# A change to a kernel

A Trainium2 kernel in raw Bass for eight cores. Each change is traced through the code before it is run; then its result is given, and at the end why.

## The inputs

The reference program's inputs, by name, type and shape, before any split over the cores:

~~~text
L0_attn_x: float32 [4, 2048, 2048]
L0_attn_Wq: float32 [2048, 1024]
L0_attn_Wk: float32 [2048, 1024]
L0_attn_Wkg1: float32 [2048, 16]
L0_attn_Wkg2: float32 [16, 1024]
L0_attn_bkg2: float32 [1024]
L0_attn_Wv: float32 [2048, 2048]
L0_attn_Wg: float32 [2048, 2048]
L0_attn_bg: float32 [2048]
L0_attn_Wo: float32 [2048, 2048]
L0_ffn_w_gate: float32 [8192, 2048]
L0_ffn_w_up: float32 [8192, 2048]
L0_ffn_w_down: float32 [2048, 8192]
~~~

## The kernel

This version passes the check below. Parts that the changes do not touch are left out, as marked.

~~~python
import contextlib
import numpy as np
import concourse.bass as bass
import concourse.mybir as mybir
from concourse.bass_utils import run_bass_kernel_spmd
F32 = mybir.dt.float32
BF16 = mybir.dt.bfloat16
FP16 = mybir.dt.float16
FP8 = mybir.dt.float8e4
I8T = mybir.dt.int8
AF = mybir.ActivationFunctionType
OP = mybir.AluOpType
AX = mybir.AxisListType
D = 2048
H = 8
DV = 256
CH = 128
TOK = 1024
NCH = TOK // CH
# ... lines 20 to 31 left out
    return np.ascontiguousarray(h, np.float32)
def tile_cols(w, m=128):
    di, no = w.shape
    t = w.reshape(di // 128, 128, no // m, m).transpose(2, 1, 0, 3)
    return np.ascontiguousarray(t.reshape(no // m * 128, di // 128 * m))
HS = 0.125
# ... lines 38 to 44 stand in the diff
    def __call__(self, instr, sem=None):
        sem = self.sem if sem is None else sem
        self.n[sem.name] = self.n.get(sem.name, 0) + 1
        self.last = (sem, self.n[sem.name])
        instr.then_inc(sem, 1)
        return self.last
# ... lines 51 to 66 left out
STEPS_GU = gate_up_order()
# ... lines 68 to 83 left out
        self.i, self.slot, self.what, self.step = i, i % RING, what, step
# ... lines 85 to 91 left out
def entry_table():
# ... lines 93 to 119 left out
    for eng in SUMS_ATT:
        add_sum(eng, (0, 1, 2))
    pe, dma, nd, sd = 0.0, 0.0, 0, None
    for s, (kind, oc, grps) in enumerate(STEPS_GU):
# ... lines 124 to 129 left out
        while n < len(grps) and s >= NS - 2:
# ... lines 131 to 133 left out
            elif sums_left["d"] and not sums_left["u"] and dma + JOB <= pe:
# ... lines 135 to 137 left out
            elif sd and not sums_left["d"] and s > sd + 3 and dma + JOB + COPY <= pe:
# ... lines 139 to 165 left out
ENTS, ENT_AT, JOBS = entry_table()
SUMS, FJOBS = JOBS[:len(SUMS_ATT)], JOBS[len(SUMS_ATT):]
def sums_done(kind, eng):
    return max([j.count for j in JOBS if j.entry is None and j.eng == eng and
# ... lines 170 to 259 left out
    return (u // 4, u % 4) if u < 8 else (2 + u % 2, (u - 8) // 2)
RU, B4, n_ru, n_b4 = {}, {}, 0, 0
for d in range(5):
    for c in range(NCH):
        us = [("v", d, c)] + ([("s", d, 0), ("s", d, 1)] if c == 1 else []) if d < 4 else []
        for u in us + ([("g", d - 1, c)] if d else []):
# ... lines 266 to 273 stand in the diff
    B4[("o", h, vh)] = n_b4
    n_b4 += 1
def pj(g, j):
    return 15 - j if g else j
def build():
    nc = bass.Bass("TRN2", target_bir_lowering=False)
    din = lambda name, shape: nc.dram_tensor(name, shape, F32, kind="ExternalInput").ap()
# ... lines 281 to 283 left out
    wk = din("wk", [2 * 128, 16 * 512])
# ... lines 285 to 295 left out
    c_f = din("c_f", [128, 272])
# ... lines 297 to 301 left out
    RA = lambda name, shape, dt: top.enter_context(nc.sbuf_tensor(name, shape, dt))
    SEM = lambda name: top.enter_context(nc.semaphore(name))
    hi_t = RA("hi_t", [128, 384], FP16)
    cf_t = RA("cf_t", [128, 272], F32)
# ... lines 306 to 313 left out
    rstdo = RA("rstdo", [128, 2 * NCH], F32)
# ... lines 315 to 326 left out
    idf_t, ones_t, bg_c = cf_t[:, 0:128], cf_t[:, 128:256], cf_t[:, 256:272]
# ... lines 328 to 332 left out
    KB = 1024
    O_X, O_R, O_P0, O_K, O_Q0, O_Q1 = 0, 32 * KB, 64 * KB, 96 * KB, 128 * KB, 144 * KB
    O_W, O_M = 160 * KB, 184 * KB
    assert BASE + O_M + 20 * KB <= nc.sbuf_usable_end
    def AT(name, shape, dt, off):
        return nc.alloc_sbuf_tensor_at(name, shape, dt, offset=BASE + off)
    P2 = [AT("P2_0", [128, 64, 512], FP16, O_P0), AT("P2_1", [128, 64, 512], FP16, O_X)]
    x_res = AT("x_res", [128, NCH, D], BF16, O_X)
    xq = [AT(f"xq{g}", [128, 16, 512], BF16, (O_Q0, O_Q1)[g]) for g in range(2)]
    wfb = [AT(f"wfb{i}", [128, D], F32, off) for i, off in enumerate(
        [O_W + 8 * KB * i for i in range(3)] + [O_X + 8 * KB * i for i in range(4)] + [O_M + 8 * KB])]
    tq = [AT(f"tq{i}", [128, 16, 128], FP8, O_M + 2 * KB * ((i - 2) % RING + (4 if i < 2 else 0)))
          for i in range(RING)]
    sig_scr = [AT(f"sig_scr{i}", [128, 512], FP16, O_M + (8 + i) * KB) for i in range(4)]
    bc_g = [AT(f"bc_g{i}", [128, 512], F32, O_M + (12 + 2 * i) * KB) for i in range(2)]
    wk_t = AT("wk_t", [128, 16, 1024], BF16, O_X)
    xT = AT("xT", [128, 16, 1024], BF16, O_R)
    Z = AT("Z", [128, H, 16, 128], BF16, O_P0)
    UL = AT("UL", [128, 256], FP16, O_P0)
    xh_pre = AT("xh_pre", [128, NCH, D], BF16, O_K)
    kp = AT("kp", [128, NCH, 1024], BF16, O_Q0)
    bk_tmp = AT("bk_tmp", [65, 1024], F32, O_Q0)
# ... lines 355 to 361 stand in the diff
    wkg1_t = AT("wkg1_t", [128, 16, 16], BF16, O_M + 18 * KB + 512)
    im_t = AT("im_t", [128, 256], BF16, O_M + 19 * KB)
    dl = AT("dl", [128, H * NCH], F32, O_M + 19 * KB + 512)
    bso = AT("bso", [128, 2 * NCH, 6], F32, O_M + 18 * KB)
    mvo = AT("mvo", [128, 2 * NCH, 2], F32, O_M + 18 * KB + 512)
    idb_t, mask_t = im_t[:, 0:128], im_t[:, 128:256]
    kq = AT("kq", [128, H, NCH, 2, CH], BF16, O_K)
    o_h = AT("o_h", [128, H, NCH, DV], FP16, O_K)
    wq_s = [AT(f"wq_s{i}", [128, 16, 128], BF16, O_Q0 + 4 * KB * i) for i in range(4)]
    gkln = AT("gkln", [128, 1024], FP16, O_Q1)
    gkc = AT("gkc", [128, NCH, CH], F32, O_Q1 + 2 * KB)
    e1 = AT("e1", [128, 1024], BF16, O_Q1 + 6 * KB)
    e3 = AT("e3", [128, 1024], BF16, O_Q1 + 8 * KB)
    rmask = AT("rmask", [128, NCH, CH], FP16, O_Q1 + 10 * KB)
    wv_s = [AT(f"wv_s{i}", [128, 16, 2 * DV], BF16, off)
            for i, off in enumerate((O_X, O_Q0 + 4 * KB, O_P0, O_X))]
    wg_s = [AT(f"wg_s{i}", [128, 16, DV], BF16, O_X + 16 * KB + 8 * KB * i) for i in range(2)]
    P_T = [AT(f"P_T{g}", [128, 16, 512], BF16, (O_Q0, O_Q1)[g]) for g in range(2)]
    v_p = AT("v_p", [128, NCH, 2 * DV], BF16, O_M)
    ketm = AT("ketm", [128, 2, 2, 2, CH], BF16, O_M + 8 * KB)
    amT = AT("amT", [128, 2, 2, 2, CH], BF16, O_M + 10 * KB)
    T_s = [AT(f"T_s{i}", [128, 2, DV], F32, O_M + (12 + 2 * i) * KB) for i in range(2)]
    S_b = [AT(f"S_b{i}", [128, 2, DV], BF16, O_M + (16 + i) * KB) for i in range(2)]
    wo_s = [AT(f"wo_s{b}", [128, 16, 512], BF16, O_P0 + 16 * KB * b) for b in (1, 0, 2, 3)]
    a_t = [AT(f"a_t{c}", [128, D], FP16, O_M + 4 * KB * c) for c in range(CPG)]
    ps = [top.enter_context(nc.psum_tensor(f"ps{i}", [128, 512], F32)) for i in range(8)]
    psb = [t[:].bitcast(BF16) for t in ps]
    psh = [t[:].bitcast(FP16) for t in ps]
# ... lines 390 to 392 left out
    SLOTS = [xT_q + xh, xT_q + xh] + [
        [quad(P2[g], q) for q in range(16)] + [quad(xq[g], q).bitcast(FP16) for q in range(4)]
        for g in range(2)]
    XQ_DST = [[quad(xq[g], q) for q in range(4)] for g in range(2)] + [
        [SLOTS[2 + g][XF[2 + g].idx[q]].bitcast(BF16) for q in range(16)] for g in range(2)]
    y_t = [[SLOTS[2 + g][XF[2 + g].free[c]] for c in range(CPG)] for g in range(2)]
    late = [SLOTS[2][XF[2].idx[q]] for q in range(16)]
    x1_t = [[late[g * 4 + c].bitcast(BF16) for c in range(CPG)] for g in range(2)]
    out_t = [[late[8 + 2 * c + h].bitcast(F32) for h in range(2)] for c in range(CPG)]
# ... lines 402 to 414 stand in the diff
    s_wq = [SEM(f"wq_loaded{i}") for i in range(4)]
    s_qm, s_qe, s_ked = SEM("q_mm"), SEM("q_decayed"), SEM("k_decayed")
    s_wv, s_wg = [SEM(f"wv_loaded{i}") for i in range(4)], [SEM(f"wg_loaded{i}") for i in range(2)]
    s_rm, s_re = SEM("proj_mm"), SEM("proj_evacuated")
    s_sig2 = SEM("gate_sigmoid")
    s_b4, s_b4e = SEM("bank4_mm"), SEM("bank4_copied")
    s_am, s_amk = SEM("a_mm"), SEM("a_masked")
    s_kv, s_tu, s_sb = SEM("kv_mm"), SEM("state_updated"), SEM("state_bf")
# ... lines 423 to 428 left out
    s_wab, s_wav = SEM("weight_abs"), SEM("weight_abs_vector")
# ... lines 430 to 467 left out
            return tern_d[i * 128:(i + 1) * 128, :]
        r = 2 * i + "gu".index(kind)
        return tern_gu[r * 128:(r + 1) * 128, :]
    def int8_tile(x, i):
        buf = SLOTS[x.n][x.A[i % 4 // 2]].bitcast(I8T)
# ... lines 473 to 478 stand in the diff
        c = x_chunk(n)
        return t1p[n % 2][0:16, :] if n < 8 else t1o[0:16, c * 128:(c + 1) * 128]
    def tensor_program(t):
        t.wait_ge(s_cst[0], 16 * 5)
        t.wait_ge(s_set, 2)
        def x_transposes(n):
            t.wait_ge(s_lx, n + 1)
            for half in range(2):
                u = 2 * n + half
                if u >= 2:
                    t.wait_ge(s_xte, u - 1)
                for i in range(8):
                    j = half * 8 + i
                    mm = t.transpose(out=psb[4 + half][:, i * 128:(i + 1) * 128],
                                     in_=xhat_dst(n)[:, j * 128:(j + 1) * 128], identity=idb_t)
                mm.then_inc(s_xtp, 1)
        def gate1(n):
            c = x_chunk(n)
            t.wait_ge(s_xte, 2 * n + 2)
            if n >= 1:
                t.wait_ge(s_t1c, n)
            for j in range(16):
                mm = t.matmul(out=ps[7][0:16, 0:128], lhsT=wkg1_t[:, j, :],
                              rhs=xT[:, j, c * 128:(c + 1) * 128], start=(j == 0), stop=(j == 15))
            mm.then_inc(s_t1m, 1)
# ... lines 504 to 511 left out
        def suffix(n, half):
            w = 2 * n + half
            t.wait_ge(s_gk, w + 1)
            t.matmul(out=ps[2 + half][:, 0:512], lhsT=UL[:, 0:128],
                     rhs=gk[n % 2][:, half * 512:(half + 1) * 512], start=(n == 0), stop=True,
                     skip_group_check=True).then_inc(s_um, 1)
        def suffix_rest(n, half):
            w = 2 * n + half
            t.wait_ge(s_dec, w + 1)
            t.matmul(out=ps[2 + half][:, 0:512], lhsT=UL[:, 128:256],
# ... lines 522 to 567 stand in the diff
                t.wait_ge(s_t1c, 16)
            else:
                t.wait_ge(s_gkl, h)
            for half in range(2):
                mm = t.matmul(out=ps[4 + half][:, 0:512], lhsT=wkg2_t[:, h * 128:(h + 1) * 128],
# ... lines 573 to 575 left out
        for m in range(16):
            h, half = m // 2, m % 2
            t.wait_ge(s_ke, m - 3) if m >= 4 else t.wait_ge(s_ze, 29 + m)
            for j in range(16):
                mm = t.matmul(out=ps[m % 4][:, 0:512], lhsT=wk_t[:, j, h * 128:(h + 1) * 128],
# ... lines 581 to 597 left out
        def bank_free(r):
            if r >= 3:
                t.wait_ge(s_re, r - 2)
            elif r == 0:
# ... lines 602 to 632 left out
        def block(e, r):
            n, b = 4 * e + r, B4[("k", e, r)]
            t.wait_ge(s_ked, 2 * e + 2)
            if n == 0:
                t.wait_ge(s_gkl, H)
            t.wait_ge(s_b4e, b)
# ... lines 639 to 645 left out
                for hh in range(2):
                    mm = t.matmul(out=ps[3][:, (2 * i + hh) * 128:(2 * i + hh + 1) * 128],
                                  lhsT=kq[:, 2 * e + hh, 2 * r + i, 0, :],
                                  rhs=kq[:, 2 * e + hh, 2 * r + i, 1, :], start=True, stop=True)
            mm.then_inc(s_am, 1)
# ... lines 651 to 659 stand in the diff
            n, r = 8 * e + c, 4 * e + c // 2
            t.wait_ge(s_re, RU[("v", e, c)] + 1)
            if c < 7:
                if 7 * e + c >= 1:
                    t.wait_ge(s_tu, 2 * (7 * e + c))
                t.wait_ge(s_b4e, B4[("k", e, c // 2)] + 1)
# ... lines 666 to 682 left out
        for d in range(5):
            e, f = d - 1, d - 2
            for c in range(NCH):
                if e >= 0 and not (d == 4 and c == 7):
                    chunk(e, c)
                if d < 4:
                    values(d, c)
                    if c == 1:
                        state0(d, 0)
# ... lines 692 to 701 stand in the diff
                    gates(e, c)
        def wo_part(G, u, js):
            cb, ci = wo_order(G, u)
            for j in js:
                mm = t.matmul(out=ps[u % 4][:, 0:512],
# ... lines 707 to 713 left out
            t.wait_ge(s_we, 16 * G + u - 3)
            wo_part(G, u, range(16))
        t.wait_ge(s_re, n_ru)
        t.wait_ge(s_amk, 16)
        t.wait_ge(s_b4e, B4[("o", 5, 1)] + 1)
# ... lines 719 to 724 stand in the diff
        t.wait_ge(s_b4e, n_b4)
        for ci in range(CPG):
            wo_part(0, ci, range(12, 16))
        def weight_sums(n):
            t.wait_ge(s_sr, n + 1)
            t.wait_ge(s_oe, 4 * NCH) if n == 0 else t.wait_ge(s_bcc, 4 if n == 1 or DOWN_FIRST else 5)
            t.matmul(out=ps[7][:, 0:1], lhsT=ones_t, rhs=sred[:, 0:1], start=True,
                     stop=True).then_inc(s_sm, 1)
        bank16 = psh[4:7]
        max16, bank7 = psh[7], ps[7]
        def prep_transposes(x, c):
            t.wait_ge(s_xh, x.n * CPG + c + 1)
            if x.n == 0 and c == 0:
                t.wait_ge(s_b4e, n_b4)
                t.wait_ge(s_tu, 7 * H)
                t.wait_ge(s_oe, 4 * NCH)
# ... lines 741 to 836 left out
        for step in range(WO0 + 4, 0):
            beside(step)
            wo_unit(step >= WO1, step - (WO1 if step >= WO1 else WO0))
        for step in range(NSTEP):
# ... lines 841 to 845 left out
    def vector_program(v):
        own = Own(v, own_v)
# ... lines 848 to 852 left out
        def x_stats(n):
            v.wait_ge(s_xin[n % 2], 16 * (n // 2 + 1))
            if n >= 1:
                own.wait()
            for i in range(4):
                own(v.bn_stats(out=bst[:, 0, 6 * i:6 * i + 6],
                               in_=xin[n % 2][:, i * 512:(i + 1) * 512]))
            own.wait()
            if n >= 2:
                v.wait_ge(s_lx, n - 1)
            own(v.bn_aggr(out=mvx[:, n % 2, :], in_=bst[:, 0, :]), s_lv)
        def x_norm(n):
            v.wait_ge(s_lr, n + 1)
            if n >= 10:
                v.wait_ge(s_xtp, 2 * (n - 1))
            v.tensor_scalar(out=xhat_dst(n), in0=xin[n % 2][:], scalar1=mvx[:, n % 2, 0:1],
                            scalar2=rstdx[:, n % 2:n % 2 + 1], op0=OP.subtract,
                            op1=OP.mult).then_inc(s_lx, 1)
        def t1_copy(n):
            v.wait_ge(s_t1m, n + 1)
            if 2 <= n < 8:
                v.wait_ge(s_zm, 2 * (n - 1))
# ... lines 875 to 884 stand in the diff
                job_loaded(v, j)
                own(v.tensor_reduce(out=scol[:, j.col:j.col + 1], in_=wfb[j.slot][:], axis=AX.X,
                                    op=OP.add, apply_absolute_value=True), s_wav)
        x_stats(0)
        x_norm(0)
        v.wait_ge(s_cst[0], 16 * 5)
# ... lines 891 to 915 stand in the diff
        own(v.memset(rmask[:, :, 0:1], 0.0))
        own.wait()
        def decay_scan(h):
            v.wait_ge(s_gkl, h + 1)
            if h >= 1:
                v.wait_ge(s_e, h)
            v.tensor_tensor_scan(out=gkc[:].rearrange("p c f -> p (c f)"),
                                 data0=rmask[:].rearrange("p c f -> p (c f)"), data1=gkln[:],
                                 initial=0.0, op0=OP.mult, op1=OP.add).then_inc(s_sc, 1)
        decay_scan(0)
        for h in range(H):
# ... lines 927 to 929 left out
            for half in range(2):
                m = 2 * h + half
                v.wait_ge(s_qm, m + 1)
                v.tensor_tensor(out=kq[:, h, 4 * half:4 * half + 4, 1, :],
# ... lines 934 to 936 left out
                                op=OP.mult).then_inc(s_qe, 1)
            v.wait_ge(s_ke, 2 * h + 2)
            v.tensor_tensor(out=kq[:, h, :, 0, :], in0=kq[:, h, :, 0, :],
                            in1=e3[:].rearrange("p (c f) -> p c f", c=NCH),
                            op=OP.mult).then_inc(s_ked, 1)
# ... lines 942 to 951 left out
        def gates(e, n):
            r, h, oc, half = RU[("g", e, n)], 2 * e + n // 4, n // 2 % 2, n % 2
            dst = P_T[half][:, pj(half, 2 * h + oc), :]
            v.wait_ge(s_sig2, 8 * e + n + 1)
            v.scalar_tensor_tensor(out=dst, in0=ps[r % 3][:, 0:512],
                                   scalar=bg_c[:, 2 * h + oc:2 * h + oc + 1], in1=dst, op0=OP.add,
                                   op1=OP.mult).then_inc(s_re, 1)
        def block(e, r):
            n = 4 * e + r
            v.wait_ge(s_b4, B4[("k", e, r)] + 1)
            v.tensor_copy(out=ketm[:, n % 2].rearrange("p c h f -> p (c h f)"),
                          in_=psb[4][:, 0:512]).then_inc(s_b4e, 1)
            v.wait_ge(s_am, n + 1)
            v.tensor_tensor(out=amT[:, n % 2].rearrange("p c h f -> p (c h) f"),
                            in0=ps[3][:, 0:512].rearrange("p (c f) -> p c f", c=4),
                            in1=mask_t[:, None, :].to_broadcast([128, 4, CH]),
                            op=OP.mult).then_inc(s_amk, 1)
        def state_bf(e, c):
# ... lines 970 to 974 left out
            for hh in range(2):
                own.need(tok_T.get((e % 2, hh)))
                src, dst, col = T_s[e % 2][:, hh, :], S_b[n % 2][:, hh, :], 8 * (2 * e + hh) + c - 1
                if c == 0:
                    i = v.tensor_copy(out=dst, in_=src)
                else:
                    i = v.tensor_scalar(out=dst, in0=src, scalar1=dl[:, col:col + 1], scalar2=None,
                                        op0=OP.mult, op1=OP.bypass)
                tok_S[e % 2, hh] = own(i, s_sb)
        def state(e, c):
            v.wait_ge(s_kv, 7 * e + c + 1)
            for hh in range(2):
# ... lines 987 to 990 left out
                else:
                    i = v.scalar_tensor_tensor(out=T, in0=T, scalar=dl[:, col:col + 1], in1=kv,
                                               op0=OP.mult, op1=OP.add)
                tok_T[e % 2, hh] = own(i, s_tu)
        def o_stats(e, c):
            v.wait_ge(s_oe, 8 * e + c + 1)
            for hh in range(2):
                own(v.bn_stats(out=bso[:, 2 * c + hh, :], in_=o_h[:, 2 * e + hh, c, :]))
        def o_aggr(e):
            own.wait()
            if e >= 1:
# ... lines 1002 to 1010 stand in the diff
                own(i, s_on if n == 2 * NCH - 1 else None)
        def gate_o(h, vh):
            v.wait_ge(s_b4, B4[("o", h, vh)] + 1)
# ... lines 1014 to 1020 stand in the diff
            for c in range(NCH):
                if e >= 0 and c < 7:
                    state(e, c)
                    state_bf(e, c + 1)
                if d < 4:
                    values(d, c)
                    if c == 1:
                        state0(d, 0)
# ... lines 1029 to 1038 stand in the diff
                    o_stats(f, 7)
                    o_aggr(f)
                if e >= 0:
# ... lines 1042 to 1052 stand in the diff
        def wo_stats(G, u):
            cb, ci = wo_order(G, u)
            v.wait_ge(s_we, 16 * G + u + 1)
            a = a_t[ci % 2 if G else ci]
            own(v.bn_stats(out=bstw[:, ci, 6 * cb:6 * cb + 6], in_=a[:, cb * 512:(cb + 1) * 512]))
            if cb == 3:
                own.wait()
                own(v.bn_aggr(out=mvw[:, ci, :], in_=bstw[:, ci, :]), s_av)
        def x1_sum(G, ci):
            a = a_t[ci % 2 if G else ci]
            v.wait_ge(s_ar, 4 * G + ci + 1)
            tok = own(v.tensor_scalar(out=a[:], in0=a[:], scalar1=mvw[:, ci, 0:1],
                                      scalar2=rstdw[:, ci:ci + 1], op0=OP.subtract, op1=OP.mult))
# ... lines 1066 to 1076 left out
        def weight_scales(n):
            col = slice(n, n + 1)
            v.wait_ge(s_sm, n + 1)
            own(v.tensor_scalar(out=s_col[:, col], in0=ps[7][:, 0:1], scalar1=1.0 / (D * I8),
                                scalar2=EPS, op0=OP.mult, op1=OP.max))
            own.wait()
            own(v.tensor_scalar(out=s127[:, col], in0=s_col[:, col], scalar1=1.0 / 127.0,
                                scalar2=None, op0=OP.mult, op1=OP.bypass))
            own(v.reciprocal(out=is_col[:, col], in_=s_col[:, col]), s_sc2)
        weight_sums(0)
        bank7, max16 = ps[7], psh[7]
        written = [{} for _ in XF]
        scaled = [None] * len(XF)
        def clamp(e):
            v.wait_ge(s_wsc, e.job.count)
            wait_slot(v, e)
            if e.i == 2:
                v.wait_ge(s_x1, NCH)
# ... lines 1095 to 1103 left out
        def xhat(x, c):
# ... lines 1105 to 1107 left out
            v.tensor_scalar(out=xh[c], in0=x_res[:, x.n * CPG + c, :], scalar1=mv[:, c, 0:1],
                            scalar2=rstd[:, c:c + 1], op0=OP.subtract,
                            op1=OP.mult).then_inc(s_xh, 1)
# ... lines 1111 to 1135 left out
        def diag(x, i, col):
            d = SLOTS[x.n][x.M if i else x.spare].bitcast(F32)[:, 512:1024]
            own.wait()
            for c in range(CPG):
                own(v.tensor_scalar(out=d[:, c * 128:(c + 1) * 128], in0=idf_t,
                                    scalar1=col[:, c:c + 1], scalar2=None, op0=OP.mult,
                                    op1=OP.bypass), s_dg if c == CPG - 1 else None)
        def columns(x):
# ... lines 1144 to 1148 left out
            if x.n < 2:
                own(v.tensor_scalar(out=am1[g][:], in0=amx[:], scalar1=CW2 / HS, scalar2=EPS,
                                    op0=OP.mult, op1=OP.max))
# ... lines 1152 to 1154 left out
                own(v.tensor_scalar(out=kcol[:], in0=kcol[:], scalar1=127.0 * CW2 / HS, scalar2=None,
                                    op0=OP.mult, op1=OP.bypass))
                diag(x, 0, kcol)
                own(v.tensor_scalar(out=gcol[:], in0=am1[g][:], scalar1=s127[:, 0:1], scalar2=None,
                                    op0=OP.mult, op1=OP.bypass))
                diag(x, 1, gcol)
            else:
                own(v.tensor_tensor(out=amx[:], in0=amx[:], in1=am1[g][:], op=OP.mult))
                own.wait()
                own(v.tensor_scalar(out=gcol[:], in0=amx[:], scalar1=CW8 / HS, scalar2=EPS,
                                    op0=OP.mult, op1=OP.max))
# ... lines 1166 to 1168 left out
                own(v.tensor_tensor(out=kcol[:], in0=kcol[:], in1=am1[g][:], op=OP.mult))
                own.wait()
                own(v.tensor_scalar(out=kcol[:], in0=kcol[:], scalar1=127.0 * CW8 / HS, scalar2=None,
                                    op0=OP.mult, op1=OP.bypass))
                diag(x, 0, kcol)
                own(v.tensor_scalar(out=deq8[g][:], in0=gcol[:], scalar1=s127[:, 2:3], scalar2=None,
                                    op0=OP.mult, op1=OP.bypass))
        def bcast_copy(x, i):
            v.wait_ge(s_bc, x.b_bc + i + 1)
            dst = bc_g[x.n][:] if i else SLOTS[x.n][x.spare].bitcast(F32)[:, 0:512]
            tok = own(v.tensor_copy(out=dst, in_=bank7[:, 0:512]), s_bcc)
            if i == 0:
                scaled[x.n] = tok
        def quantise(x, i):
# ... lines 1183 to 1187 left out
            v.tensor_tensor(out=int8_tile(x, i).rearrange("p (j f) -> p j f", j=4),
                            in0=S[x.idx[i]].rearrange("p (j f) -> p j f", j=4),
                            in1=k.unsqueeze(1).to_broadcast([128, 4, 512]),
                            op=OP.mult).then_inc(s_q8, 1)
# ... lines 1192 to 1200 left out
        def final_sum(g, c):
            v.wait_ge(s_fr, g + 1)
            tok = own(v.tensor_scalar(out=y_t[g][c], in0=y_t[g][c], scalar1=mv[:, c, 0:1],
                                      scalar2=rstd[:, c:c + 1], op0=OP.subtract, op1=OP.mult))
# ... lines 1205 to 1240 left out
        def silu(keep):
            while len(pending) > keep:
# ... lines 1243 to 1245 left out
                silu_at[0] = own(v.tensor_tensor(out=P, in0=P, in1=sig_scr[n % 4][:], op=OP.mult), s_sg)
        silu_at, n_gate = [None], [0]
        def gate_up(step):
            kind, oc, _ = STEPS_GU[step]
            if step == FIRST_C:
                v.wait_ge(s_x1s, 16)
                for slot in range(3, 7):
                    wait_job(v, [j for j in JOBS if j.slot == slot][-1])
            if step in (FIRST_UP, NGU - 1):
                silu(0)
            for k, g in UNITS[step]:
                P = P2[g][:, oc, :]
                v.wait_ge(s_gu, k + 1)
                if kind == "g":
                    tok = own(v.tensor_tensor(out=P, in0=ps[k % 4][:, 0:512], in1=bc_g[g][:],
                                              op=OP.mult), s_gue)
# ... lines 1262 to 1264 left out
                else:
                    own.need(silu_at[0])
                    own(v.scalar_tensor_tensor(out=P, in0=ps[k % 4][:, 0:512], scalar=s127[:, 1:2],
                                               in1=P, op0=OP.mult, op1=OP.mult), s_gue)
        for step in range(WO0, 0):
# ... lines 1270 to 1275 left out
            wo_stats(int(step >= WO1), step - (WO1 if step >= WO1 else WO0))
        for step in range(NSTEP):
# ... lines 1278 to 1297 left out
    def scalar_program(s):
        own = Own(s, own_a)
        s.wait_ge(s_set, 1)
        sums = iter([j for j in SUMS if j.eng == "a"])
        def weight_abs(j):
            job_loaded(s, j)
            w = wfb[j.slot][:]
            s.activation(out=w, in_=w, func=AF.Abs,
                         accum_out=scol[:, j.col:j.col + 1]).then_inc(s_wab, 1)
        def sum_some(n):
            for _, j in zip(range(n), sums):
                weight_abs(j)
        def x_rstd(n):
            s.wait_ge(s_lv, n + 1)
            if n >= 2:
                s.wait_ge(s_lx, n - 1)
            own(s.activation(out=rstdx[:, n % 2:n % 2 + 1], in_=mvx[:, n % 2, 1:2], func=AF.Ln,
                             bias=EPS))
            own.wait()
            own(s.activation(out=rstdx[:, n % 2:n % 2 + 1], in_=rstdx[:, n % 2:n % 2 + 1],
                             func=AF.Exp, scale=-0.5), s_lr)
        def x_transposed(n):
            c = x_chunk(n)
# ... lines 1321 to 1327 stand in the diff
        def gate_ln(n, half):
            w = 2 * n + half
            s.wait_ge(s_zm, w + 1)
            own(s.activation(out=ps[6][:, 0:512], in_=ps[6][:, 0:512], func=AF.Exp, scale=-1.0))
            own.wait()
            if n >= 2:
                s.wait_ge(s_lm, 2 * (n - 1))
            s.activation(out=gk[n % 2][:, half * 512:(half + 1) * 512], in_=ps[6][:, 0:512],
                         func=AF.Ln, bias=1.0).then_inc(s_gk, 1)
# ... lines 1337 to 1374 stand in the diff
            if h == 0:
                s.wait_ge(s_lx, 16)
            else:
                s.wait_ge(s_sc, h)
            for half in range(2):
                own(s.activation(out=ps[4 + half][:, 0:512], in_=ps[4 + half][:, 0:512],
                                 func=AF.Exp, scale=-1.0))
# ... lines 1382 to 1386 left out
        def decays(h):
# ... lines 1388 to 1391 left out
            own(s.activation(out=e1[:], in_=flat, func=AF.Exp, scale=-1.0 / 16.0))
            own(s.activation(out=e3[:], in_=flat, func=AF.Exp, scale=1.0 / 16.0, bias=-LN16))
            s.activation(out=dl[:, 8 * h:8 * h + 8], in_=gkc[:, :, CH - 1], func=AF.Exp,
                         scale=-1.0 / 16.0).then_inc(s_e, 1)
        for m in range(16):
            h, half = m // 2, m % 2
            s.wait_ge(s_km, m + 1)
            s.activation(out=kq[:, h, 4 * half:4 * half + 4, 0, :],
                         in_=ps[m % 4][:, 0:512].rearrange("p (c f) -> p c f", c=4),
                         func=AF.Copy).then_inc(s_ke, 1)
# ... lines 1402 to 1404 left out
            elif m % 2 and m > 1:
                sum_some(1)
        for h in range(H):
            if h < 7:
                gate_own(h + 1)
            sum_some(1)
            if h < 7:
                decays(h + 1)
        def o_copy(e, c):
            n = 8 * e + c
            s.wait_ge(s_om, n + 1)
            s.activation(out=o_h[:, 2 * e:2 * e + 2, c, :],
                         in_=ps[6 + n % 2][:, 0:512].rearrange("p (h f) -> p h f", h=2),
                         func=AF.Copy).then_inc(s_oe, 1)
        def gate_sig(e, n):
            r, h, oc, half = RU[("g", e, n)], 2 * e + n // 4, n // 2 % 2, n % 2
            s.wait_ge(s_rm, r + 1)
            if e == 0 and n == 0:
                s.wait_ge(s_ked, H)
# ... lines 1424 to 1426 left out
        def o_rstd(e):
# ... lines 1428 to 1430 left out
            own(s.activation(out=rstdo[:], in_=rstdo[:], func=AF.Exp, scale=-0.5), s_or)
        for d in range(5):
            e, f = d - 1, d - 2
            for c in range(NCH):
                if e >= 0 and not (d == 4 and c == 7):
                    o_copy(e, c)
                if f >= 0 and c == 1:
                    o_rstd(f)
                if d == 4 and c == 6:
# ... lines 1440 to 1446 stand in the diff
            s.wait_ge(s_wm, 16 * G + u + 1)
            if G and cb == 0:
                s.wait_ge(s_x1, (1, 2, CPG + 1, CPG + 2)[ci])
            s.activation(out=a_t[ci % 2 if G else ci][:, cb * 512:(cb + 1) * 512],
                         in_=ps[u % 4][:, 0:512], func=AF.Copy).then_inc(s_we, 1)
            if cb == 3:
                wo_rstd(4 * G + ci)
        def wo_rstd(n):
# ... lines 1455 to 1458 left out
            own(s.activation(out=rstdw[:, col], in_=rstdw[:, col], func=AF.Exp, scale=-0.5), s_ar)
        bank16 = psh[4:7]
        def scale(j):
# ... lines 1462 to 1465 left out
            s.activation(out=w.bitcast(I8T)[:, 0:D], in_=w, func=AF.Copy,
                         scale=is_col[:, m:m + 1]).then_inc(s_wsc, 1)
        def inv_std(sem):
            own(s.activation(out=rstd[:], in_=mv[:, :, 1], func=AF.Ln, bias=EPS))
            own.wait()
            own(s.activation(out=rstd[:], in_=rstd[:], func=AF.Exp, scale=-0.5), sem)
        def prep_rstd(x, c):
# ... lines 1473 to 1477 left out
            own(s.activation(out=rstd[:, c:c + 1], in_=rstd[:, c:c + 1], func=AF.Exp, scale=-0.5), s_pr)
        def transposed(x, c):
            for half in range(2):
                u = x.n * 24 + 2 * c + half
                s.wait_ge(s_hb, u + 1)
                s.activation(out=P2[1][:, 48 + half * 8:56 + half * 8, c * 128:(c + 1) * 128],
                             in_=bank16[u % 3].rearrange("p (j f) -> p j f", j=8),
                             func=AF.Copy).then_inc(s_hbe, 1)
        def hadamard_out(x, q):
            for jo in range(4):
                u = x.b_hb + 4 * q + jo
                s.wait_ge(s_hb, u + 1)
                s.activation(out=SLOTS[x.n][x.out[q]][:, jo * 512:(jo + 1) * 512],
                             in_=ps[4 + u % 3][:, 0:512], func=AF.Copy).then_inc(s_hbe, 1)
# ... lines 1492 to 1497 left out
        def widen(x, i):
            s.wait_ge(s_q8, x.b_q + i + 1)
            s.activation(out=XQ_DST[x.n][i], in_=int8_tile(x, i), func=AF.Copy).then_inc(s_xq, 1)
# ... lines 1501 to 1516 left out
                    if x.t_qc[i] == step:
                        widen(x, i)
        for step in range(WO0, 0):
            if step == -7:
                for j in jobs_of_step(-1):
# ... lines 1522 to 1528 stand in the diff
        for step in range(NSTEP):
            for j in jobs_of_step(step):
                scale(j) if j.entry else weight_abs(j)
            beside_first(step)
            if step < NGU:
# ... lines 1534 to 1541 left out
            else:
                d = step - NGU
                g, cb = d // 64, d // 16 % 4
                if d % 16 == 15:
                    for tok in range(CPG):
                        s.wait_ge(s_dnb, d // 16 * 4 + tok + 1)
                        s.activation(out=y_t[g][tok][:, cb * 512:(cb + 1) * 512],
                                     in_=ps[tok][:, 0:512], func=AF.Copy,
# ... lines 1550 to 1555 left out
        inv_std(s_fr)
    def gpsimd_program(p):
        p.dma_start(out=im_t[:], in_=c_bf).then_inc(s_cst[0], 16)
        p.dma_start(out=hi_t[:], in_=c_hf[:, 0:384]).then_inc(s_cst[0], 16)
        p.dma_start(out=wkg1_t[:], in_=wkg1.rearrange("p (j c) -> p j c", j=16)
# ... lines 1561 to 1571 stand in the diff
            p.dma_start(out=wq_s[h % 4][:], in_=wq[h * 128:(h + 1) * 128, :].rearrange(
                "p (j c) -> p j c", j=16)).then_inc(s_wq[h % 4], 16)
        def load_wv(d):
            p.dma_start(out=wv_s[d][:], in_=wv[d * 128:(d + 1) * 128, :].rearrange(
                "p (j c) -> p j c", j=16)).then_inc(s_wv[d], 16)
# ... lines 1577 to 1595 left out
        p.wait_ge(s_ked, H)
# ... lines 1597 to 1621 left out
        p.wait_ge(s_x1, NCH)
# ... lines 1623 to 1644 left out
    def sync_program(y):
        def load_x(n):
            c = x_chunk(n)
            if n >= 2:
                y.wait_ge(s_lx, n - 1)
            src = x_pre if n < 8 else x_own
            y.dma_start(out=xin[n % 2][:], in_=src[c * 128:(c + 1) * 128, :]
                        ).then_inc(s_xin[n % 2], 16)
        src = {"g": wgt, "u": wut, "d": wdt}
        seen = set()
        def load_job(j):
            if j.prev:
                wait_job(y, j.prev)
            if j.slot not in seen and 3 <= j.slot < 7:
                y.wait_ge(s_x1s, 16)
                y.wait_ge(s_xh, 8)
            if j.slot not in seen and j.slot == 7:
                y.wait_ge(s_gue, NUNIT)
                y.wait_ge(s_sg, 2 * 64)
            seen.add(j.slot)
# ... lines 1665 to 1685 stand in the diff
        for e in ENTS:
            if e.of is not None:
                wait_slot(y, e)
                y.wait_ge(s_st[e.of.slot], 16 * e.of.nstore)
                y.dma_start(out=tq[e.slot][:].rearrange("p j c -> p (j c)"), in_=copy_of(e.what)
                            ).then_inc(s_tl[e.slot], 16)
            while njob < len(JOBS) and JOBS[njob].pos <= e.i:
                load_job(JOBS[njob])
                njob += 1
# ... lines 1695 to 1703 left out
def stage_shared(inp):
# ... lines 1705 to 1708 left out
    after = (jj > ii).astype(np.float32)
# ... lines 1710 to 1714 left out
    return dict(
        wq=tile_cols(f(inp["L0_attn_Wq"])),
        wk=tile_cols(f(inp["L0_attn_Wk"]), 512),
# ... lines 1718 to 1731 left out
        c_f=np.concatenate([eye, np.ones((128, 128), np.float32),
# ... lines 1733 to 1750 left out
        seq, half = c // 2, c % 2
# ... lines 1752 to 1758 left out
        seq, half = c // 2, c % 2
        out[seq, half * TOK:(half + 1) * TOK, :] = res.results[c]["y"]
    return out
~~~

## The check

Each version is built for the chip and then run in the instruction-level simulator with its race detector on. The run must end, and the outputs must be finite and agree with the reference within bounds. A version can fail by a data race, a semaphore race, a deadlock, NaN or inf, wrong values, a read of memory that it has not written, or a refusal by the build. The simulator fills memory that was never written with NaN and refuses most reads of bytes that still belong to an earlier tile.

## Change 1, to the kernel above

~~~diff
--- before.py
+++ after.py
@@ -38,7 +38,7 @@
 WO0, WO1 = -32, -16
 NS = 32
 RING = 6
-SUMS_ATT = "av" * 8 + "vav" * 8 + "a" * 56
+SUMS_ATT = "av" * 5 + "vav" * 6 + "a" * (6 + 8 + 40 + 6)
 class Own:
     def __init__(self, h, sem):
         self.h, self.sem, self.n, self.last, self.met = h, sem, {}, None, {}
@@ -266,8 +266,8 @@
             RU[u] = n_ru
             n_ru += 1
         bs = [("k", d - 1, c // 2 + 1)] if d and c in (0, 2, 4) else []
-        bs += [("o", 2 * (d - 2) + (c - 2) // 2, c % 2)] if d >= 2 and 2 <= c <= 5 else []
-        for b in bs + ([("k", d, 0)] if d < 4 and c == 6 else []):
+        bs += [("k", d, 0)] if d < 4 and c == 6 else []
+        for b in bs + ([("o", 2 * (d - 2) + (c - 4) // 2, c % 2)] if d >= 2 and c >= 4 else []):
             B4[b] = n_b4
             n_b4 += 1
 for h, vh in ((6, 0), (6, 1), (7, 0), (7, 1)):
@@ -355,7 +355,8 @@
     xin = [AT(f"xin{i}", [128, D], F32, O_Q1 + 8 * KB * i) for i in range(2)]
     xho = [AT(f"xho{i}", [128, D], BF16, O_M + 4 * KB * i) for i in range(2)]
     gk = [AT(f"gk{i}", [128, 1024], FP16, O_M + (8 + 2 * i) * KB) for i in range(2)]
-    dec = [AT(f"dec{i}", [128, 512], BF16, O_M + (12 + i) * KB) for i in range(2)]
+    dec = [AT(f"dec{i}", [128, 512], BF16, O_P0 + (1 + i) * KB) for i in range(5)]
+    wk_f = [AT(f"wk_f{i}", [128, 4, 512], F32, O_P0 + 8 * KB * (i + 1)) for i in range(3)]
     t1o = AT("t1o", [65, 1024], BF16, O_M + 14 * KB)
     wkg2_t = AT("wkg2_t", [65, 1024], BF16, O_M + 16 * KB)
     t1p = [AT(f"t1p{i}", [65, 128], BF16, O_M + 18 * KB + 256 * i) for i in range(2)]
@@ -402,13 +403,13 @@
     own_v, own_a = SEM("own_vector"), SEM("own_scalar")
     s_cst, s_set = [SEM(f"consts{i}") for i in range(2)], SEM("setup_vector")
     s_xin = [SEM(f"x_loaded{i}") for i in range(2)]
-    s_wk = [SEM(f"wk_loaded{i}") for i in range(2)]
+    s_wkf, s_wk = [SEM(f"wk_loaded{i}") for i in range(3)], [SEM(f"wk_cast{i}") for i in range(2)]
     s_lv, s_lr, s_lx = SEM("ln_var"), SEM("ln_rstd"), SEM("ln_done")
     s_xtp, s_xte = SEM("x_transposed"), SEM("x_transposed_copied")
     s_t1m, s_t1c = SEM("t1_mm"), SEM("t1_copied")
     s_zm, s_gk = SEM("gk_mm"), SEM("gk_ready")
     s_um, s_dec, s_lm = SEM("suffix_mm"), SEM("decay_ready"), SEM("suffix_added")
-    s_kp, s_kpe = SEM("kpre_mm"), SEM("kpre_ready")
+    s_kp, s_kpe = [SEM(f"kpre_mm{i}") for i in range(2)], [SEM(f"kpre_ready{i}") for i in range(2)]
     s_zz, s_ze = SEM("state_xk_mm"), SEM("state_xk_copied")
     s_km, s_ke = SEM("k_mm"), SEM("k_copied")
     s_zo, s_gkl, s_sc, s_e = SEM("gk_own_mm"), SEM("gk_own_ln"), SEM("gk_scanned"), SEM("decays_ready")
@@ -473,6 +474,12 @@
         return buf[:, i % 2 * D:(i % 2 + 1) * D]
     def x_chunk(n):
         return 7 - n % 8
+    def dec_of(n, half):
+        return dec[2 + n % 3 if half else n % 2]
+    def cast_wk(op, h, i):
+        h.wait_ge(s_wkf[i % 3], 16 * (i // 3 + 1))
+        op(out=wk_t[:, i % 4 * 4:i % 4 * 4 + 4, i // 4 * 512:i // 4 * 512 + 512], in_=wk_f[i % 3][:]
+           ).then_inc(s_wk[i % 2], 1)
     def xhat_dst(n):
         return xh_pre[:, x_chunk(n), :] if n < 8 else xho[n % 2][:]
     def t1_dst(n):
@@ -522,46 +529,60 @@
                      rhs=gk[n % 2][:, half * 512:(half + 1) * 512], start=False, stop=True,
                      skip_group_check=True).then_inc(s_lm, 1)
         def k_prefix(n, half):
-            w, c = 2 * n + half, x_chunk(n)
+            c = x_chunk(n)
             if n == 0:
-                t.wait_ge(s_wk[half], 16 * 4)
-            if w >= 2:
-                t.wait_ge(s_kpe, w - 1)
+                t.wait_ge(s_wk[0], 2 * half + 2)
+                t.wait_ge(s_wk[1], 2 * half + 2)
+            if n >= 1:
+                t.wait_ge(s_kpe[half], n)
             for j in range(16):
                 mm = t.matmul(out=ps[half][:, 0:512], lhsT=xT[:, j, c * 128:(c + 1) * 128],
                               rhs=wk_t[:, j, half * 512:(half + 1) * 512], start=(j == 0),
                               stop=(j == 15))
-            mm.then_inc(s_kp, 1)
+            mm.then_inc(s_kp[half], 1)
         x_transposes(0)
         gate1(0)
+        x_transposes(1)
         gate2(0, 0)
+        gate1(1)
         gate2(0, 1)
+        suffix(0, 0)
+        suffix(0, 1)
         for n in range(8):
-            x_transposes(n + 1)
-            for half in range(2):
-                suffix(n, half)
-            k_prefix(n, 0)
-            gate1(n + 1)
-            k_prefix(n, 1)
+            x_transposes(n + 2)
             if n < 7:
                 gate2(n + 1, 0)
-                for half in range(2):
-                    suffix_rest(n, half)
+            k_prefix(n, 0)
+            if n < 7:
+                suffix_rest(n, 0)
+                suffix_rest(n, 1)
                 gate2(n + 1, 1)
-        t.wait_ge(s_kpe, 16)
+            gate1(n + 2)
+            if n >= 3:
+                k_prefix(n - 3, 1)
+            if n < 7:
+                suffix(n + 1, 0)
+                suffix(n + 1, 1)
+        for n in range(5, 8):
+            k_prefix(n, 1)
+        t.wait_ge(s_kpe[0], 8)
         t.wait_ge(s_dec, 16)
         for q in range(32):
             half, j = q // 16, q % 16
+            if q == 16:
+                t.wait_ge(s_kpe[1], 8)
             if q >= 4:
                 t.wait_ge(s_ze, q - 3)
+            elif q == 1:
+                t.wait_ge(s_kpe[1], 8)
             for c in range(NCH):
                 mm = t.matmul(out=ps[q % 4][:, 0:512], lhsT=xh_pre[:, c, j * 128:(j + 1) * 128],
                               rhs=kp[:, c, half * 512:(half + 1) * 512], start=(c == 0),
                               stop=(c == NCH - 1))
             mm.then_inc(s_zz, 1)
-            if q % 4 == 1 and q // 4 < 7:
-                x_transposes(9 + q // 4)
-            if q % 4 == 3 and q // 4 < 7:
+            if q % 4 == 1 and q // 4 < 6:
+                x_transposes(10 + q // 4)
+            if q % 4 == 0 and 1 <= q // 4 < 7:
                 gate1(9 + q // 4)
         def gate_own(h):
             if h == 0:
@@ -651,9 +672,9 @@
         def o_transposes(h, vh):
             b = B4[("o", h, vh)]
             t.wait_ge(s_on, h // 2 + 1)
-            t.wait_ge(s_b4e, b)
+            t.wait_ge(s_b4e, b - (h == 6 and vh == 1 or h == 7))
             for c in range(NCH):
-                mm = t.transpose(out=psh[4][:, c * 128:(c + 1) * 128],
+                mm = t.transpose(out=psh[4 + (h >= 6 and vh)][:, c * 128:(c + 1) * 128],
                                  in_=o_h[:, h, c, vh * 128:(vh + 1) * 128], identity=idh_t)
             mm.then_inc(s_b4, 1)
         def chunk(e, c):
@@ -692,10 +713,10 @@
                         state0(d, 1)
                 if e >= 0 and c in (0, 2, 4):
                     block(e, c // 2 + 1)
-                if f >= 0 and 2 <= c <= 5:
-                    o_transposes(2 * f + (c - 2) // 2, c % 2)
                 if d < 4 and c == 6:
                     block(d, 0)
+                if f >= 0 and c >= 4:
+                    o_transposes(2 * f + (c - 4) // 2, c % 2)
                 if e >= 0:
                     if d == 4 and c == 6:
                         chunk(e, 7)
@@ -719,6 +740,7 @@
         t.wait_ge(s_wo[0], 16)
         for ci in range(CPG):
             wo_part(0, ci, range(12))
+        t.wait_ge(s_tu, 7 * H)
         for h in (6, 7):
             o_transposes(h, 0)
             o_transposes(h, 1)
@@ -875,10 +897,10 @@
             v.tensor_copy(out=t1_dst(n), in_=ps[7][0:16, 0:128]).then_inc(s_t1c, 1)
         def k_decay(n, half):
             w, c = 2 * n + half, x_chunk(n)
-            v.wait_ge(s_kp, w + 1)
+            v.wait_ge(s_kp[half], n + 1)
             v.wait_ge(s_dec, w + 1)
             v.tensor_tensor(out=kp[:, c, half * 512:(half + 1) * 512], in0=ps[half][:, 0:512],
-                            in1=dec[half][:], op=OP.mult).then_inc(s_kpe, 1)
+                            in1=dec_of(n, half)[:], op=OP.mult).then_inc(s_kpe[half], 1)
         sums = iter([j for j in SUMS if j.eng == "v"])
         def weight_abs(n):
             for _, j in zip(range(n), sums):
@@ -891,25 +913,35 @@
         v.wait_ge(s_cst[1], 16 * 2)
         v.tensor_tensor(out=wkg2_t[64:65, :], in0=bk_tmp[64:65, :], in1=wkg2_t[64:65, :],
                         op=OP.subtract).then_inc(s_set, 1)
+        cast_wk(v.tensor_copy, v, 0)
         x_stats(1)
         t1_copy(0)
         x_norm(1)
+        cast_wk(v.tensor_copy, v, 2)
         x_stats(2)
+        t1_copy(1)
+        x_norm(2)
+        x_stats(3)
         for n in range(8):
-            x_norm(n + 2)
-            x_stats(n + 3)
-            t1_copy(n + 1)
+            x_norm(n + 3)
+            x_stats(n + 4)
             k_decay(n, 0)
-            k_decay(n, 1)
-            weight_abs(1)
-        for i in range(7):
-            if i + 10 < 16:
-                x_norm(i + 10)
+            t1_copy(n + 2)
+            if n >= 3:
+                k_decay(n - 3, 1)
+                weight_abs(1)
+            elif n < 2:
+                cast_wk(v.tensor_copy, v, 4 + 2 * n)
+        k_decay(5, 1)
+        k_decay(6, 1)
+        k_decay(7, 1)
+        for i in range(6):
             if i + 11 < 16:
-                x_stats(i + 11)
-            t1_copy(9 + i)
+                x_norm(i + 11)
+            if i + 12 < 16:
+                x_stats(i + 12)
+            t1_copy(10 + i)
             weight_abs(2)
-        weight_abs(2)
         v.wait_ge(s_lx, 16)
         own(v.memset(rmask[:], 1.0))
         own.wait()
@@ -1002,9 +1034,9 @@
                 v.wait_ge(s_on, e)
             for n in range(2 * NCH):
                 own(v.bn_aggr(out=mvo[:, n, :], in_=bso[:, n, :]), s_ov if n == 2 * NCH - 1 else None)
-        def o_norm(e):
+        def o_norm(e, part):
             v.wait_ge(s_or, e + 1)
-            for n in range(2 * NCH):
+            for n in range(NCH * part, NCH * part + NCH):
                 o = o_h[:, 2 * e + n % 2, n // 2, :]
                 i = v.tensor_scalar(out=o, in0=o, scalar1=mvo[:, n, 0:1],
                                     scalar2=rstdo[:, n:n + 1], op0=OP.subtract, op1=OP.mult)
@@ -1014,7 +1046,7 @@
             v.wait_ge(s_re, RU[("g", h // 2, 7)] + 1)
             for g in range(2):
                 dst = P_T[g][:, pj(g, 2 * h + vh), :]
-                own(v.tensor_tensor(out=dst, in0=psh[4][:, g * 512:(g + 1) * 512], in1=dst,
+                own(v.tensor_tensor(out=dst, in0=psh[4 + (h >= 6 and vh)][:, g * 512:(g + 1) * 512], in1=dst,
                                     op=OP.mult), s_b4e if g else None)
         for d in range(5):
             e, f = d - 1, d - 2
@@ -1029,10 +1061,10 @@
                         state0(d, 1)
                 if e >= 0 and c in (0, 2, 4):
                     block(e, c // 2 + 1)
-                if f >= 0 and 2 <= c <= 5:
-                    gate_o(2 * f + (c - 2) // 2, c % 2)
                 if d < 4 and c == 6:
                     block(d, 0)
+                if f >= 0 and c >= 4:
+                    gate_o(2 * f + (c - 4) // 2, c % 2)
                 if d < 4 and c == 7:
                     state_bf(d, 0)
                 if f >= 0 and c == 0:
@@ -1042,11 +1074,12 @@
                     gates(e, c)
                     if c >= 1:
                         o_stats(e, c - 1)
-                if f >= 0 and c == 1:
-                    o_norm(f)
+                if f >= 0 and c in (1, 2):
+                    o_norm(f, c - 1)
         o_stats(3, 7)
         o_aggr(3)
-        o_norm(3)
+        o_norm(3, 0)
+        o_norm(3, 1)
         for h in (6, 7):
             gate_o(h, 0)
             gate_o(h, 1)
@@ -1321,7 +1354,7 @@
             for half in range(2):
                 s.wait_ge(s_xtp, 2 * n + half + 1)
                 if n >= 8:
-                    s.wait_ge(s_kp, 2 * (n - 7))
+                    s.wait_ge(s_kp[1], n - 7)
                 s.activation(out=xT[:, half * 8:half * 8 + 8, c * 128:(c + 1) * 128],
                              in_=psb[4 + half].rearrange("p (j f) -> p j f", j=8),
                              func=AF.Copy).then_inc(s_xte, 1)
@@ -1337,38 +1370,54 @@
         def decay(n, half):
             w = 2 * n + half
             s.wait_ge(s_um, w + 1)
-            if n >= 1:
-                s.wait_ge(s_kpe, w - 1)
-            s.activation(out=dec[half][:], in_=ps[2 + half][:, 0:512], func=AF.Exp,
+            if half and n >= 3:
+                s.wait_ge(s_kpe[1], n - 2)
+            elif half == 0 and n >= 2:
+                s.wait_ge(s_kpe[0], n - 1)
+            s.activation(out=dec_of(n, half)[:], in_=ps[2 + half][:, 0:512], func=AF.Exp,
                          scale=-1.0 / 16.0, bias=-LN16).then_inc(s_dec, 1)
         own(s.activation(out=rstdx[:, 0:1], in_=cst_t[:, 1:2], func=AF.Ln, bias=EPS))
         own.wait()
+        def cast(out, in_):
+            return s.activation(out=out, in_=in_, func=AF.Copy)
         x_rstd(0)
+        cast_wk(cast, s, 1)
+        x_transposed(0)
         x_rstd(1)
-        x_transposed(0)
+        cast_wk(cast, s, 3)
+        x_transposed(1)
         gate_ln(0, 0)
         gate_ln(0, 1)
         x_rstd(2)
+        decay(0, 0)
+        decay(0, 1)
+        x_rstd(3)
         for n in range(8):
-            x_transposed(n + 1)
-            decay(n, 0)
-            decay(n, 1)
-            x_rstd(n + 3)
-            sum_some(1)
+            x_transposed(n + 2)
             if n < 7:
                 gate_ln(n + 1, 0)
+            x_rstd(n + 4)
+            if n < 2:
+                cast_wk(cast, s, 5 + 2 * n)
+            elif n >= 3:
+                sum_some(1)
+            if n < 7:
                 gate_ln(n + 1, 1)
+                decay(n + 1, 0)
+                decay(n + 1, 1)
         for q in range(32):
             half, j = q // 16, q % 16
-            if q % 4 == 1 and q // 4 < 5:
-                x_rstd(11 + q // 4)
+            if q % 4 == 1 and q // 4 < 4:
+                x_rstd(12 + q // 4)
             s.wait_ge(s_zz, q + 1)
+            if q == 0:
+                s.wait_ge(s_kpe[1], 8)
             s.activation(out=Z[:, 4 * half:4 * half + 4, j, :],
                          in_=ps[q % 4][:, 0:512].rearrange("p (h f) -> p h f", h=4),
                          func=AF.Copy).then_inc(s_ze, 1)
-            if q % 4 == 1 and q // 4 < 7:
-                x_transposed(9 + q // 4)
-            if q % 4 == 3:
+            if q % 4 == 1 and q // 4 < 6:
+                x_transposed(10 + q // 4)
+            if q % 4 == 3 and q // 4 < 6:
                 sum_some(1)
         def gate_own(h):
             s.wait_ge(s_zo, h + 1)
@@ -1440,7 +1489,7 @@
                     o_copy(e, 7)
                 if e >= 0:
                     gate_sig(e, c)
-                sum_some(c not in (3, 7) if 0 < d < 4 else c % 2 == 0)
+                sum_some((1, 2, 1, 1, 1, 2, 1, 0)[c] if 0 < d < 4 else 1 if d == 0 else c < 5)
         o_rstd(3)
         def wo_copy(G, u):
             cb, ci = wo_order(G, u)
@@ -1522,7 +1571,7 @@
                     scale(j)
             beside_first(step)
             wo_copy(int(step >= WO1), step - (WO1 if step >= WO1 else WO0))
-            if step < WO1:
+            if step < WO1 - 4 and step % 2:
                 sum_some(1)
             beside_last(step)
         n_gate = 0
@@ -1561,11 +1610,6 @@
                     ).then_inc(s_cst[0], 16)
         p.dma_start(out=UL[:], in_=c_hf[:, 384:640]).then_inc(s_cst[0], 16)
         p.dma_start(out=wkg2_t[:], in_=wkg2).then_inc(s_cst[0], 16)
-        for half in range(2):
-            for q in range(4):
-                p.dma_start(out=wk_t[:, 4 * q:4 * q + 4, half * 512:(half + 1) * 512],
-                            in_=wk[half * 128:(half + 1) * 128, q * 2048:(q + 1) * 2048].rearrange(
-                                "p (j n) -> p j n", j=4)).then_inc(s_wk[half], 16)
         def load_wq(h):
             if h >= 4:
                 p.wait_ge(s_qm, 2 * (h - 4) + 2)
@@ -1665,21 +1709,38 @@
             kind, i = j.what
             y.dma_start(out=wfb[j.slot][:], in_=src[kind][i * 128:(i + 1) * 128, :]
                         ).then_inc(s_wfl[j.slot], 16)
+        def load_wk(i):
+            if i >= 3:
+                y.wait_ge(s_wk[(i - 3) % 2], (i - 3) // 2 + 1)
+            y.dma_start(out=wk_f[i % 3][:], in_=wk[i // 4 * 128:i // 4 * 128 + 128,
+                                                  i % 4 * 2048:i % 4 * 2048 + 2048].rearrange(
+                "p (j n) -> p j n", j=4)).then_inc(s_wkf[i % 3], 16)
         load_x(0)
         y.dma_start(out=bk_tmp[64:65, :], in_=bkg2).then_inc(s_cst[1], 16)
+        y.dma_start(out=cf_t[:], in_=c_f).then_inc(s_cst[1], 16)
+        load_wk(0)
+        load_wk(1)
         load_x(1)
-        y.dma_start(out=cf_t[:], in_=c_f).then_inc(s_cst[1], 16)
+        load_wk(2)
         load_x(2)
+        load_wk(3)
         load_x(3)
+        for i in range(4, 7):
+            load_wk(i)
         njob = 0
-        for n in range(12):
-            if n < 8:
-                load_x(n + 4)
-            for _ in range(2 if n < 8 else 3):
+        for n in range(8):
+            load_x(n + 4)
+            if n == 0:
+                load_wk(7)
+            for _ in range(2 if n >= 3 else 0):
                 load_job(JOBS[njob])
                 njob += 1
-            if n >= 8:
-                load_x(n + 4)
+        for n in range(12, 16):
+            load_job(JOBS[njob])
+            load_job(JOBS[njob + 1])
+            load_job(JOBS[njob + 2])
+            njob += 3
+            load_x(n)
         while njob < len(SUMS):
             load_job(JOBS[njob])
             njob += 1
~~~

### Trace

1. The hunks, in order.
- `SUMS_ATT`: from 16+24+56=96 characters to 10+18+60=88; it sets how the weight sums are split.
- `B4`: "o" units move to c 4..7, with ("k",d,0) ahead of them.
- `dec` becomes five 1 KiB tiles at O_P0+1..6 KiB; new `wk_f` is three 8 KiB tiles at O_P0+8..32 KiB.
- Semaphores: `s_wkf` x3; `s_wk` counts casts; `s_kp` and `s_kpe` become pairs by half.
- `dec_of`, `cast_wk` are new helpers.
- Tensor: `k_prefix` waits and increments; the eight-trip loop is reordered, with half 1 three trips late; the q loop is shifted.
- `o_transposes`/`gate_o`: bank 5 for h>=6, vh=1; a new `s_tu` wait.
- Vector: casts, `k_decay`, reordered loop; `o_norm` split in two.
- Scalar: `s_kp[1]` wait, `decay` waits, casts, reordered loop, new sum counts.
- Gpsimd: wk loads removed. Sync: `load_wk` added, job loads shifted.

2. Bytes. UL is 256 FP16 = 512 B at O_P0, dec ends at O_P0+6 KiB, and wk_f covers 8 to 32 KiB, so nothing here overlaps. Z shares all 32 KiB. Its q=0 write touches byte offsets 0, 4, 8 and 12 KiB, hence UL, dec[3] and wk_f[0]. UL's reads precede the q matmuls on the PE, where matmuls complete in program order. dec[3] serves n=1,4,7 of half 1, and `if q == 0: s.wait_ge(s_kpe[1], 8)` covers it. The dec reads of half 0 are covered by the tensor wait `s_kpe[0], 8` before s_zz. wk_f reads end before `t.wait_ge(s_wk[...], 4)` in k_prefix(0,1).

3. Cast chain. Loads 0,1,2 need no wait. load_wk(3) waits s_wk[0]>=1, from vector cast 0. load_wk(4) waits s_wk[1]>=1, load 5 s_wk[0]>=2, load 6 s_wk[1]>=2, and load 7 s_wk[0]>=3. Vector casts 0,2,4,6 and scalar casts 1,3,5,7, so each semaphore has a single incrementing engine. k_prefix(0,0) asks 2 and 2, i.e. casts 0..3 (columns 0:512). k_prefix(0,1) asks 4 and 4. Load 7 needs cast 4, in vector trip 0 after k_decay(0,0), which needs only casts 0..3. No cycle arises in the loads. The cast is fp32 SBUF to bf16 SBUF on VectorE and ScalarE; no quoted rule forbids that.

4. Opening, before the loops. PE: x_transposes(0), gate1(0), x_transposes(1), gate2(0,0), gate1(1), gate2(0,1), suffix(0,0), suffix(0,1). x_transposes(1) needs s_lx 2 from x_norm(1), which needs x_rstd(1). Scalar runs x_rstd(0), cast 1, x_transposed(0), x_rstd(1), so that is available. gate1(1) needs t1c 1 and xte 4; x_transposed(1) comes before gate_ln(0,0). decay(0,0) and decay(0,1) take um 1 and 2, giving s_dec=2, and x_rstd(3) follows. The opening moves.

5. Does the slot wait in `decay` protect the right reader? dec[2+n%3] was last read by k_decay(n-3,1), which brings s_kpe[1] to n-2, and `s.wait_ge(s_kpe[1], n - 2)` matches. For half 0, dec[n%2] was read by k_decay(n-2,0), and s_kpe[0]>=n-1 matches. As protection both counts are exact. Whether they can be met in program order is a separate question.

6. Trips 0 to 2.
- Trip 0: PE does x_transposes(2), gate2(1,0), k_prefix(0,0), suffix_rest(0,0) and (0,1) (s_dec 1, 2: present), gate2(1,1), gate1(2), suffix(1,0) and (1,1). Scalar does x_transposed(2), gate_ln(1,0), x_rstd(4), cast 5, gate_ln(1,1), decay(1,0) and decay(1,1), so s_dec=4; decay(1,1) has no kpe wait.
- Trip 1: suffix_rest(1,·) asks 3 and 4. Scalar then runs decay(2,0), which asks s_kpe[0]>=1 from k_decay(0,0), and decay(2,1) without a wait; s_dec=6.
- Trip 2, PE: suffix_rest(2,·) asks 5 and 6, and suffix(3,0), suffix(3,1) bring s_um to 8. No half-1 prefix yet, because `if n >= 3: k_prefix(n - 3, 1)` is false.
- Trip 2, scalar: gate_ln(3,0), x_rstd(6), gate_ln(3,1), then decay(3,0), which asks s_kpe[0]>=2 from k_decay(1,0). s_dec=7.

7. decay(3,1), end of scalar trip 2: half=1 and n=3, so it waits `s_kpe[1]` >= 1. The only increment is k_decay(0,1), in vector trip 3, and that waits `s_kp[1]` >= 1, i.e. k_prefix(0,1). Where does the PE issue k_prefix(0,1)? In PE trip 3, in this order: x_transposes(5), gate2(4,0), k_prefix(3,0), `suffix_rest(3, 0)`, `suffix_rest(3, 1)`, gate2(4,1), gate1(5), and only then `k_prefix(n - 3, 1)`. suffix_rest(3,1) has w=7 and `t.wait_ge(s_dec, w + 1)`, so s_dec>=8. The eighth s_dec increment is decay(3,1) itself.

8. Can anything else supply the counts? s_dec is incremented only in `decay`, once per call: (0,0) to (3,0) make 7. s_kpe[1] is incremented only by `k_decay(·, 1)`. The earliest vector call of that form is `k_decay(n - 3, 1)` at n=3, and the trailing calls come after the loop. On the PE, queue waits hold later instructions, since the page on TensorE gives only LDWEIGHTS a pull-ahead while matmuls stay in order. The cycle is closed: scalar decay(3,1) -> vector k_decay(0,1) -> PE k_prefix(0,1) -> PE suffix_rest(3,1) -> scalar decay(3,1). The vector engine has a second link: `t1_copy(5)` stands ahead of k_decay(0,1) and needs gate1(5), also behind suffix_rest(3,1).

9. Is an earlier fault possible in the part that runs? The gk slots: gate_ln(n) waits s_lm>=2(n-1), met by suffix_rest(n-2). ps[0] is gated by `t.wait_ge(s_kpe[half], n)`. ps[2] and ps[3] are rewritten by suffix_rest only after s_dec. t1p: t1_copy(n) waits s_zm>=2(n-1). x_transposes waits s_xte u-1 for banks 4 and 5. These are ordered, and the job loads from n>=3 use wfb slots apart from these bytes.

10. Later places, briefly. x_transposed(8) waits s_kp[1]>=1, the last reader of xT chunk 7. q=1 waits s_kpe[1]>=8 for ps[1], and q=16 waits for the half-1 kp data. `o_transposes` into psh[5] at the tail has the new s_tu wait; the bank 5 users lie in partly omitted lines. `SUMS_ATT` matching against the calls falls in omitted code too. None of these is reached.

11. Weighing. The cycle in steps 7 and 8 rests on printed lines, needs no timing and happens on every schedule, in trip 3 of the first phase. Everything before it appears ordered. The forecast is that the run stops with the PE at s_dec>=8, scalar at s_kpe[1]>=1 and vector at s_t1m>=6.

Verdict before the run: it deadlocks (chance of passing: 2 in 100).

### Result

The version deadlocked.

~~~text
DeadlockException: Deadlock detected!
simulate(): machine quiescent with 5 timeline(s) still parked — deadlock:
  Core 0: DVE waits for PE, PE waits for ACT, ACT waits for DVE.
  Core 0: DVE is stuck at I-12383 (EventSemaphore, just before kernel.py:897): t1_mm (Sem117) is 5 and must be >= 6. PE I-485 (Matmult, kernel.py:508) would add 1, but comes 22 instructions after I-463, where PE is stuck; 10 more instructions would add to it.
  Core 0: PE is stuck at I-463 (EventSemaphore, just before kernel.py:528): decay_ready (Sem122) is 7 and must be >= 8. ACT I-16100 (Activation, kernel.py:1377) would add 1, but comes 1 instruction after I-16099, where ACT is stuck; 8 more instructions would add to it.
  Core 0: ACT is stuck at I-16099 (EventSemaphore, just before kernel.py:1377): kpre_ready1 (Sem127) is 0 and must be >= 1. DVE I-12388 (TensorTensor, kernel.py:902) would add 1, but comes 5 instructions after I-12383, where DVE is stuck; 7 more instructions would add to it.
  Core 0: PL is stuck at I-18672 (EventSemaphore, just before kernel.py:1616): state_xk_mm (Sem128) is 0 and must be >= 32. PE I-894 (Matmult, kernel.py:579) would add 1, but comes 431 instructions after I-463, where PE is stuck; 31 more instructions would add to it.
  Core 0: SP is stuck at I-19054 (EventSemaphore, just before kernel.py:1710): weight_abs (Sem175) is 0 and must be >= 1. ACT I-16116 (Activation, kernel.py:1338) would add 1, but comes 17 instructions after I-16099, where ACT is stuck; 174 more instructions would add to it.
~~~

## Trying a fix

Steps 7 and 8 of the trace found this fault: ACT's kpre_ready1 0 of 1, PE's decay_ready 7 of 8 and DVE's t1_mm 5 of 6. Half 1 runs three trips late with three `dec` tiles; a repair needs a fourth, in the gap below `wk_f`.

~~~diff
--- before.py
+++ after.py
@@ -356,5 +356,5 @@
     xho = [AT(f"xho{i}", [128, D], BF16, O_M + 4 * KB * i) for i in range(2)]
     gk = [AT(f"gk{i}", [128, 1024], FP16, O_M + (8 + 2 * i) * KB) for i in range(2)]
-    dec = [AT(f"dec{i}", [128, 512], BF16, O_P0 + (1 + i) * KB) for i in range(5)]
+    dec = [AT(f"dec{i}", [128, 512], BF16, O_P0 + (1 + i) * KB) for i in range(6)]
     wk_f = [AT(f"wk_f{i}", [128, 4, 512], F32, O_P0 + 8 * KB * (i + 1)) for i in range(3)]
     t1o = AT("t1o", [65, 1024], BF16, O_M + 14 * KB)
@@ -476,5 +476,5 @@
         return 7 - n % 8
     def dec_of(n, half):
-        return dec[2 + n % 3 if half else n % 2]
+        return dec[2 + n % 4 if half else n % 2]
     def cast_wk(op, h, i):
         h.wait_ge(s_wkf[i % 3], 16 * (i // 3 + 1))
@@ -1371,6 +1371,6 @@
             w = 2 * n + half
             s.wait_ge(s_um, w + 1)
-            if half and n >= 3:
-                s.wait_ge(s_kpe[1], n - 2)
+            if half and n >= 4:
+                s.wait_ge(s_kpe[1], n - 3)
             elif half == 0 and n >= 2:
                 s.wait_ge(s_kpe[0], n - 1)
~~~

decay(3,1) now needs no kpe wait. decay(n,1) asks for k_decay(n-4,1), whose prefix the PE issues in trip n-1, ahead of suffix_rest(n,1), so the cycle opens. The new tile ends at O_P0+7 KiB, below wk_f at 8; the wait for 8 before Z's first write covers it. Later phases are unproved: the sum counts agree at 88 only if the left-out branch gives six, and bank 5 at the tail is new. Chance of passing: 83 in 100.

The patched version passed the check.

The pass confirms that four half-1 slots open the cycle and that the later phases meet the check, though the patched version was not run on a chip. The forecast's "only if the left-out branch gives six" rests on left-out lines. The patch cures the fault and adds no wait; it gives up 1 KiB of the gap below `wk_f` and no part of the change. The other hunks passed together, so none is proven alone. The try's "a repair needs a fourth" is too strong. By the printed lines, three tiles would also do if `k_prefix(n - 3, 1)` stood ahead of `suffix_rest(n, ·)` on the PE and `k_decay(n - 3, 1)` ahead of `t1_copy(n + 2)` on the vector engine; that order was not run.

## Why change 1 failed

The rule is that of in-order semaphore waits: no count can come from an instruction that stands behind a wait that needs it. It follows from the code and the deadlock report. Before the change `k_prefix(n, 1)` stood ahead of `suffix_rest(n, ·)`, and each decay waited for a reader of the previous trip. The Trainium skill's page on debugging hangs names unsatisfiable waits as a cause, so a chip would hang too (not run).

The trace in hindsight. Steps 7 and 8 decided it and hold: they found the closed chain and showed that no other instruction supplies the counts. The three waits forecast in step 11 are those of the message. Step 5 rightly kept slot protection apart from whether the wait can be met. Step 10 left the bank 5 users and the `SUMS_ATT` matching open on left-out lines; the patched version keeps both, and its pass settles them only for the check.

To carry over. When a consumer is delayed by k trips, check that its buffer ring has enough slots given the order within a trip: if an engine waits for the producer of trip n before it issues the consumer of trip n-k, k slots close a cycle. Either k+1 slots or an earlier place for the consumer on every engine involved opens it. Run the first trip in which the slot wait becomes active on every engine.
